# A change to a kernel

A Trainium2 kernel in raw Bass. Each change is traced through the code before it is run; then its result is given, and at the end why.

## The inputs

From the reference program:

~~~python
kernel_name = 'mk_flamingo_gated_d1_seqx_r8_89dc6f'
~~~

The reference program's inputs, by name, type and shape:

~~~text
x: float32 [8, 100, 256]
ctx_2048: float32 [8, 1444, 256]
g_xattn: float32 [1]
g_ffn: float32 [1]
L0_xattn_Wq: float32 [256, 2048]
L0_xattn_Wk: float32 [256, 2048]
L0_xattn_Wv: float32 [256, 2048]
L0_xattn_Wo: float32 [2048, 256]
L0_ffn_gate_w: float32 [64, 256]
L0_ffn_w_gate: float32 [64, 176, 256]
L0_ffn_w_up: float32 [64, 176, 256]
L0_ffn_w_down: float32 [64, 256, 176]
L0_ffn_sh_gate: float32 [352, 256]
L0_ffn_sh_up: float32 [352, 256]
L0_ffn_sh_down: float32 [256, 352]
~~~

## The kernel

This version passes the check below. Parts that the changes do not touch are left out, as marked.

~~~python
from contextlib import ExitStack
import numpy as np
import concourse.bass as bass
from concourse import mybir
ALU = mybir.AluOpType
ACT = mybir.ActivationFunctionType
AX = mybir.AxisListType
F32 = mybir.dt.float32
F16 = mybir.dt.float16
BF16 = mybir.dt.bfloat16
U32 = mybir.dt.uint32
B, S, D = 8, 100, 256
H, HD = 16, 128
KV = 1444
DC = D // 128
KC = 12
KP = -(-KV // KC)
KLAST = KV - (KC - 1) * KP
KPAD = KC * KP
Q = H * S
TILES = -(-Q // 128)
TLAST = Q - (TILES - 1) * 128
PAIRS = B // 2
EPS = 1e-5
QSCALE = float(HD) ** -0.5
PSCALE = 16384.0
F16MAX = 65504.0
E, F, FS, TOPK = 64, 176, 352, 6
NTOK = B * S
CAP = 2 * -(-NTOK * TOPK // E)
SC = 2
SP_ = CAP // SC
FP = 88
FC = F // FP
FSC = FS // FP
SHARED_DOWN = (7, 2)
SHARED_UP = (5, 6, 4)
DUMP = E * CAP
SUMP = 95
assert (NTOK + CAP) % SUMP == 0 and DUMP == 128 * SP_
RW = D + 1 + E
UN = 8
STEPS = 2 * TILES
GROUPS = [(0, 1), (2, 3), (4, 5), (6, 7), (8, 9), (10, 11, 12)]
NG = len(GROUPS)
def tile_rows(t):
    return TLAST if t % TILES == TILES - 1 else 128
def group_of(t):
    return min((t % TILES) // 2, NG - 1)
def group_width(g):
    return sum(tile_rows(t) for t in GROUPS[g])
AHEAD = 3
Q_AFTER = {n: AHEAD + n for n in range(H // 2 - AHEAD)}
AHEAD_EARLY = {26: [(0, 0)], 27: [(1, 0), (1, 1)]}
AHEAD_LATE = {26: [(0, 1)], 28: [(2, 0), (2, 1)]}
TBANKS = KC // 4
def t_fills(s):
    return [("T", s - 1, k) for k in range(TBANKS)] if 1 <= s <= STEPS else []
def q_fills(s):
    return [("q", Q_AFTER[s], c) for c in range(DC)] if s in Q_AFTER else []
def ahead_fills(s, late):
    return [("ahead", hp, c) for hp, c in (AHEAD_LATE if late else AHEAD_EARLY).get(s, [])]
FILL = {}
for _s in range(STEPS + 3):
    for _f in t_fills(_s) + q_fills(_s) + ahead_fills(_s, False) + ahead_fills(_s, True):
        FILL[_f] = len(FILL)
FILLS = len(FILL)
N_AT = {3 + n // 2: [n - n % 2, n - n % 2 + 1] for n in range(H)}
def n_fills(s, first):
    return [("N", h, 0) for h in N_AT.get(s, [])] if first else []
FIRST_FILL = {}
for _s in range(STEPS + 3):
    for _f in t_fills(_s) + q_fills(_s) + n_fills(_s, True) + ahead_fills(_s, False) + ahead_fills(_s, True):
        FIRST_FILL[_f] = len(FIRST_FILL)
assert len(FIRST_FILL) == FILLS + H and H % 2 == 0
assert FILLS % 2 == 0 and FILLS == H // 2 * DC + TBANKS * STEPS
PV = {}
for _j in range(2):
    _o = _j * TILES
    for _g in range(4):
        PV[_o + 2 * _g + 3] = (_j, _g, 0, 6)
        PV[_o + 2 * _g + 4] = (_j, _g, 6, 12)
    for _n in range(3):
        PV[_o + 11 + _n] = (_j, 4, 4 * _n, 4 * _n + 4)
    PV[_o + 14] = (_j, 5, 0, 6)
    PV[_o + 15] = (_j, 5, 6, 12)
Y_STEP = {16: 0, 28: 1}
ALL_STEPS = STEPS + 3
ROUTE_AT = {0: 16, 1: 1}
ROUTE_STAGES = 12
LINKS = {0: 2, 1: 2, 6: 4, 7: 5, 8: 2, 10: 5, 11: 7}
BATCH_LINKS = sum(LINKS.values())
def links_before(stage):
    return sum(n for at, n in LINKS.items() if at < stage)
def routing_at(step, first):
    out = []
    for j, start in ROUTE_AT.items():
        if 0 <= step - start < ROUTE_STAGES and not (j == 1 and first):
            out.append((-1 if j == 1 else 0, step - start))
    return out
XFILLS = PAIRS
assert XFILLS == 4 and H % 4 == 0
SETUP_FILLS = H + XFILLS
FIRST_FILLS = SETUP_FILLS + AHEAD * DC
LATER_FILLS = FIRST_FILLS + len(FIRST_FILL) - FILLS
assert SETUP_FILLS % 2 == 0 and AHEAD * DC % 2 == 0
def fill_number(f, i, first):
    if first:
        return FIRST_FILLS + FIRST_FILL[f], FIRST_FILL[f] % 2
    return LATER_FILLS + i * FILLS + FILL[f], FILL[f] % 2
QUADS = H // 4
PIECES = 10
def gated_cross_attention_moe(nc, x, ctx_rows, ctx_cols, wq_t, wk_t, wv_t, wo, g_xattn, g_ffn, gate_t,
                              egu_t, ed_t, sg_t, su_t, sd_t, out):
    xn_rows = nc.dram_tensor("xn_rows", [DUMP + NTOK * TOPK, RW], F32, kind="Internal").ap()
    moe_sum = [nc.dram_tensor(f"moe_sum{n}", [NTOK + CAP, D], F32, kind="Internal").ap() for n in range(2)]
    x1_rows = nc.dram_tensor("x1_rows", [B, S, D], F32, kind="Internal").ap()
    xnt_cols = nc.dram_tensor("xnt_cols", [128, DC, NTOK], F32, kind="Internal").ap()
    stack = ExitStack()
    with stack:
        def sb(where, name, shape, dt=F32):
            return where.enter_context(nc.sbuf_tensor(name, shape, dt))
        def sem(name):
            return stack.enter_context(nc.semaphore(name))
        ps = stack.enter_context(nc.psum_tensor("ps", [128, 8, 512], F32))
        scores = ps[:, 0:3, :].rearrange("p a n -> p (a n)")
        stage = ps[:, 3:5, :]
        setup_bank = ps[:, 3:7, :]
        acc = ps[:, 5:7, :]
        yps = ps[:, 7, :]
        row_ps = yps[:, D:D + DC * S]
        logit_ps = yps[:, D:D + E]
        pos_ps = yps[:, D + 2 * E:D + 3 * E]
        ident = sb(stack, "ident", [128, 128])
        gates = sb(stack, "gates", [128, 4])
        stats = sb(stack, "stats", [128, B, 6])
# ... lines 137 to 150 left out
        KS = 4
# ... lines 152 to 192 left out
        probs = sb(attn, "probs", [128, 2, KPAD])
# ... lines 194 to 211 left out
        NW = 4
# ... lines 213 to 232 left out
        s_wused, s_wn = sem("s_wused"), sem("s_wn")
        s_full, s_hi, s_free = sem("s_full"), sem("s_hi"), sem("s_free")
        s_twobanks, s_part = sem("s_twobanks"), sem("s_part")
        s_scores, s_max, s_exp, s_inv, s_norm = (sem(n) for n in ("s_scores", "s_max", "s_exp", "s_inv", "s_norm"))
        s_accfull, s_uhi, s_accfree = sem("s_accfull"), sem("s_uhi"), sem("s_accfree")
        s_yfull, s_yfree = sem("s_yfull"), sem("s_yfree")
        s_yst = [sem("s_yst0"), sem("s_yst1")]
        s_raw = [sem("s_raw0"), sem("s_raw1")]
        s_split = sem("s_split")
        s_pads, s_seen = sem("s_pads"), sem("s_seen")
        s_z, s_zero = sem("s_z"), sem("s_zero")
        s_xin = [sem("s_xin0"), sem("s_xin1")]
        s_res, s_gw, s_fw, s_xnt = sem("s_res"), sem("s_gw"), sem("s_fw"), sem("s_xnt")
        s_row, s_rowps, s_rowt, s_rowst = sem("s_row"), sem("s_rowps"), sem("s_rowt"), sem("s_rowst")
        s_logit, s_nmx, s_ex, s_pos, s_slot, s_scat = (sem(n) for n in ("s_logit", "s_nmx", "s_ex", "s_pos", "s_slot", "s_scat"))
        s_shsplit, s_lasthi = sem("s_shsplit"), sem("s_lasthi")
        s_moments, s_scale = sem("s_moments"), sem("s_scale")
        s_route = sem("s_route")
        s_dseen, s_lseen = sem("s_dseen"), sem("s_lseen")
        s_const = sem("s_const")
        s_shup, s_shact, s_shh, s_shdown, s_shout = (sem(n) for n in ("s_shup", "s_shact", "s_shh", "s_shdown", "s_shout"))
        s_we = [sem(f"s_we{n}") for n in range(4)]
        s_xe = [sem(f"s_xe{n}") for n in range(UN)]
        s_guhi, s_wdhi, s_gulo, s_wlo = sem("s_guhi"), sem("s_wdhi"), sem("s_gulo"), sem("s_wlo")
        s_xt, s_xhi, s_xlo = sem("s_xt"), sem("s_xhi"), sem("s_xlo")
        s_up, s_act, s_hid, s_hhi, s_hlo, s_down, s_eo = (sem(n) for n in ("s_up", "s_act", "s_hid", "s_hhi", "s_hlo", "s_down", "s_eo"))
        s_add = [sem("s_add0"), sem("s_add1")]
        s_back = [sem("s_back0"), sem("s_back1")]
        s_out, s_fin = sem("s_out"), sem("s_fin")
        def m_factors(n):
            if n < 2:
                return w_raw[:, n, 0], w_raw[:, n, 1]
            return wv_raw[:, 4 * n:4 * n + 4], wo_raw[:, 4 * n:4 * n + 4]
        xr = x.rearrange("b s d -> s b d")
        heads4 = lambda w, n: w[bass.ds(n * 4 * HD, 4 * HD), :].rearrange("(h p) d -> p h d", p=HD)
        block = stack.enter_context(nc.Block())
        @block.sync
        def _(sp):
# ... lines 271 to 273 left out
            def weights(n):
                for dst, w in zip(m_factors(n), (wq_t, wk_t)):
                    sp.dma_start(dst, heads4(w, n)).then_inc(s_w[n], 16)
            def context(n, fresh, pieces=range(PIECES)):
                for k in pieces:
# ... lines 279 to 281 left out
                    if k < 4:
                        c, half = k // 2, k % 2
                        sp.dma_start(dst, ctx_cols[bass.ds(n, 1), c * 128:(c + 1) * 128, half * (KV // 2):(half + 1) * (KV // 2)]
                                     .rearrange("o p n -> (o p) n")).then_inc(s_raw[k % 2], 16)
                    else:
                        c = 2 * (k - 4)
                        dst = dst[:, 0:2 * D].rearrange("p (c d) -> p c d", c=2)
                        src = ctx_rows[bass.ds(n, 1), :, :].rearrange("o n d -> (o n) d")
                        if c + 2 < KC:
                            sp.dma_start(dst[0:KP], src[c * KP:(c + 2) * KP, :].rearrange("(c p) d -> p c d", p=KP)).then_inc(s_raw[k % 2], 16)
                        else:
                            sp.dma_start(dst[0:KP, 0], src[c * KP:(c + 1) * KP, :]).then_inc(s_raw[k % 2], 16)
                            sp.dma_start(dst[0:KLAST, 1], src[(c + 1) * KP:KV, :]).then_inc(s_raw[k % 2], 16)
            weights(0)
            weights(1)
# ... lines 297 to 318 left out
                             row[0:SUMP, 0:1, 0:D].to_broadcast([SUMP, (NTOK + CAP) // SUMP, D])).then_inc(s_zero, 16)
            sp.dma_start(gate_w[:], gate_t.rearrange("(c p) e -> p c e", p=128)).then_inc(s_gw, 16)
            for j in range(2):
                sp.dma_start(x1_pair[0:S, j], x[j]).then_inc(s_xin[j], 16)
            with sp.Fori(1, PAIRS) as i:
                for j in range(2):
                    context(2 * i + j, False)
                    sp.wait_ge(s_yst[j], 16 * i)
                    sp.sem_inc(s_lseen, 1)
                    sp.wait_ge(s_row, 2 * i + j - 1)
                    sp.sem_inc(s_lseen, 1)
                    sp.dma_start(x1_pair[0:S, j], x[bass.ds(2 * i + j, 1)].rearrange("o s d -> (o s) d")).then_inc(s_xin[j], 16)
            sp.wait_ge(s_free, fill_number(("q", H // 2 - 1, DC - 1), PAIRS - 1, False)[0] + 1)
            sp.dma_start(sgu[:, 0], sg_t.rearrange("(c p) f -> p c f", p=128)).then_inc(s_fw, 16)
            sp.dma_start(sgu[:, 1], su_t.rearrange("(c p) f -> p c f", p=128)).then_inc(s_fw, 16)
            sp.dma_start(shd[:], sd_t.rearrange("(c p) d -> p c d", p=FP)).then_inc(s_fw, 16)
            sp.wait_ge(s_rowst, 16 * (B - 1))
            sp.dma_start(xnt[:, :, 0:(B - 1) * S], xnt_cols[:, :, 0:(B - 1) * S]).then_inc(s_xnt, 16)
            sp.wait_ge(s_yfree, B + 1)
            def expert_weights(e, k, fresh):
                if not fresh:
                    sp.wait_ge(s_wlo, e - NW + 1)
                one = lambda w: w[bass.ds(e, 1)]
                sp.dma_start(wgu[:, k], one(egu_t).rearrange("o p c f -> (o p) c f")).then_inc(s_we[k], 16)
                sp.dma_start(wd[:, k], one(ed_t).rearrange("o p c d -> (o p) c d")).then_inc(s_we[k], 16)
            def expert_rows(e, k, turn, adds, fresh):
                if not fresh:
                    sp.wait_ge(s_add[k % 2], adds)
                src = xn_rows[bass.ds(e * CAP, CAP), :].rearrange("(c p) d -> p c d", p=SP_)
                sp.dma_start(xe[:, k, :, 0:D + 1], src[:, :, 0:D + 1]).then_inc(s_xe[k], 16)
                sp.dma_start(xe[:, k, :, D + 1:D + 1 + UN],
                             xn_rows[bass.ds(e * CAP, CAP), bass.ds(D + 1 + turn * UN, UN)].rearrange("(c p) d -> p c d", p=SP_)).then_inc(s_xe[k], 16)
            for e in range(NW):
                expert_weights(e, e, True)
            for k in range(2):
                sp.wait_ge(s_yst[k], 16 * PAIRS)
            sp.dma_start(x1[0:S], x1_rows.rearrange("b s d -> s b d")).then_inc(s_res, 16)
            for e in range(NW, NW + 2):
# ... lines 357 to 360 left out
            for e in range(NW + 2, UN):
                expert_weights(e, e % NW, False)
            with sp.Fori(1, E // UN) as i:
                for k in range(UN):
                    expert_weights(i * UN + k, k % NW, False)
# ... lines 366 to 377 left out
        def _(pool):
            link = [0]
            def chain(ins):
                link[0] += 1
                ins.then_inc(s_pool, 1)
                pool.wait_ge(s_pool, link[0])
# ... lines 384 to 390 left out
            def split(n, j, s_base):
                for k in range(PIECES):
# ... lines 393 to 406 left out
                    for src, hi, lo in parts:
                        last = nc.gpsimd.tensor_scalar(hi, src, F16MAX, -F16MAX, ALU.min, ALU.max)
                    last.then_inc(s_pool, 1)
                    pool.wait_ge(s_pool, s_base + n * PIECES + k + 1)
                    for src, hi, lo in parts:
                        last = nc.gpsimd.tensor_tensor(lo, src, hi, ALU.subtract)
                    last.then_inc(s_split, 1)
            def scale(b, reused):
                if reused:
                    pool.wait_ge(s_scat, 16 * TOPK * (b - 1))
                    pool.sem_inc(s_seen, 1)
                pool.wait_ge(s_moments, b + 1)
                pool.sem_inc(s_seen, 1)
                nc.gpsimd.tensor_tensor(rstd[0:S, 0:1], std[0:S, 0:1], minus_half[0:S], ALU.pow).then_inc(s_scale, 1)
            def store_transposed(b):
                pool.wait_ge(s_rowt, b + 1)
                pool.sem_inc(s_seen, 1)
                pool.dma_start(xnt_cols[:, :, bass.ds(b * S, S)], row_t).then_inc(s_rowst, 16)
            def dispatch(b, j):
                pool.wait_ge(s_slot, b + 1)
                pool.sem_inc(s_seen, 1)
                for k in range(TOPK):
                    nc.gpsimd.indirect_dma_start(xn_rows[:, :], bass.IndirectOffsetOnAxis(ap=scat_u[0:S, j, k:k + 1], axis=0),
                                                 row[0:S, j], None).then_inc(s_scat, 16)
# ... lines 431 to 445 left out
            def batches(i, first):
                for j in range(2):
                    pool.wait_ge(s_yfull, 2 * i + j - 1)
                    scale(2 * i + j - 2, not first)
                    split(2 * i + j, j, s_base + 1)
                    store_transposed(2 * i + j - 2)
                    dispatch(2 * i + j - 2, j)
# ... lines 453 to 468 left out
            def add_rows(e, k, adds):
                pool.wait_ge(s_eo, e + 1)
                if adds is not None:
                    pool.wait_ge(s_add[k % 2], adds)
                pool.sem_inc(s_seen, 1)
                for h in range(SC):
                    nc.gpsimd.indirect_dma_start(moe_sum[k % 2][:, :], bass.IndirectOffsetOnAxis(ap=xe[:, k, h, D:D + 1].bitcast(U32), axis=0),
                                                 eo[:, k % 2, h, :], None, compute_op=ALU.add).then_inc(s_add[k % 2], 16)
            for e in range(UN):
                add_rows(e, e, None if e < 2 else 16 * SC * (e // 2))
            with pool.Fori(1, E // UN) as i:
                for k in range(UN):
                    add_rows(UN * i + k, k, 16 * SC * (i * (UN // 2) + k // 2))
        @block.scalar
        def _(sc):
            sc.sem_inc(s_exp, 1)
            sc.wait_ge(s_var, 1)
            nc.scalar.activation(std[0:S], rstd[0:S], ACT.Sqrt).then_inc(s_std, 1)
            sc.wait_ge(s_g, 32)
            nc.scalar.activation(gates[:, 2:4], gates[:, 0:2], ACT.Tanh).then_inc(s_tanh, 1)
            def high(n, dst, src, scale=1.0):
                sc.wait_ge(s_full, n + 1)
                nc.scalar.activation(dst, src, ACT.Copy, scale=scale).then_inc(s_hi, 1)
            with sc.Fori(0, H // 4) as i:
                for k in range(4):
                    high(4 * i + k, m_hi[:, bass.ds(4 * i + k, 1)].rearrange("p o c d -> p (o c d)"), setup_bank[:, k, :])
            for u in range(XFILLS):
                high(H + u, xt_hi[:, :, u * 2 * S:(u + 1) * 2 * S], setup_bank[:, u, 0:DC * 2 * S].rearrange("p (c t) -> p c t", c=DC))
            def q_high(n, hp, c, bank):
                high(n, q_hi[:, c, :, hp * 2 * S:(hp + 1) * 2 * S].rearrange("p j (h s) -> p j h s", h=2),
                     stage[:, bank, 0:4 * S].rearrange("p (h j s) -> p j h s", h=2, j=2))
            for hp in range(AHEAD):
                for c in range(DC):
                    q_high(SETUP_FILLS + hp * DC + c, hp, c, (hp * DC + c) % 2)
            def route(b, stage_no, dst=row_t):
                if stage_no == 2:
                    sc.wait_ge(s_rowps, b + 1)
                    if not isinstance(b, int) or 0 < b < B - 1:
                        sc.wait_ge(s_rowst, 16 * b)
                    nc.scalar.activation(dst, row_ps.rearrange("p (c t) -> p c t", c=DC), ACT.Copy).then_inc(s_rowt, 1)
                elif stage_no == 5:
                    sc.wait_ge(s_nmx, b + 1)
                    nc.scalar.activation(ex[0:S], logit_ps[0:S], ACT.Exp, bias=nmx[0:S], scale=1.0, accum_out=esum[0:S]).then_inc(s_ex, 1)
            def pair(i, first, last):
                def fill_hi(f):
                    n, bank = fill_number(f, i, first)
                    src = stage[:, bank]
                    if f[0] == "N":
                        high(n, n_hi[:, f[1]].rearrange("p c d -> p (c d)"), src)
                    elif f[0] != "T":
                        q_high(n, f[1], f[2], bank)
                    else:
                        _, t, k = f
                        m = tile_rows(t)
                        off = 128 * (t % TILES - GROUPS[group_of(t)][0])
                        high(n,
                             pt_hi[group_of(t) % 2][0:KP, 4 * k:4 * k + 4, off:off + m],
                             src[0:KP, :].rearrange("p (c q) -> p c q", c=4)[:, :, 0:m])
                for s in range(ALL_STEPS):
                    for f in t_fills(s):
                        fill_hi(f)
                    if s < STEPS:
                        m = tile_rows(s)
                        sc.wait_ge(s_max, i * STEPS + s + 1)
                        nc.scalar.activation(probs[0:m, s % 2, 0:KV], scores[0:m, 0:KV], ACT.Exp,
                                             bias=neg_max[0:m, s % 2:s % 2 + 1], scale=1.0,
                                             accum_out=row_sum[0:m, s % 2:s % 2 + 1]).then_inc(s_exp, 1)
                    for f in q_fills(s) + n_fills(s, first) + ([] if last else ahead_fills(s, False)):
                        fill_hi(f)
                    if s in PV and PV[s][3] == KC:
                        j, g, _, _ = PV[s]
                        w = group_width(g)
                        for c in range(DC):
                            sc.wait_ge(s_accfull, i * 2 * NG * DC + (j * NG + g) * DC + c + 1)
                            nc.scalar.activation(ut_hi[:, c, g * 256:g * 256 + w], acc[:, c, 0:w], ACT.Copy,
                                                 scale=1.0 / PSCALE).then_inc(s_uhi, 1)
                    for f in [] if last else ahead_fills(s, True):
                        fill_hi(f)
                    if s in Y_STEP:
                        j = Y_STEP[s]
                        sc.wait_ge(s_yfree, 2 * i + j + 2)
                        sc.dma_start(x1_rows[bass.ds(2 * i + j, 1)].rearrange("o s d -> (o s) d"), x1_pair[0:S, j]).then_inc(s_yst[j], 16)
                    for j, stage_no in routing_at(s, first):
                        route(2 * i + j, stage_no)
            pair(0, True, False)
            with sc.Fori(1, PAIRS - 1) as i:
                pair(i, False, False)
            pair(PAIRS - 1, False, True)
            def up_high(k, load, used):
                sc.wait_ge(s_we[k], load)
                if used is not None:
                    sc.wait_ge(s_up, used)
                nc.scalar.activation(wgu_hi[:, k], wgu[:, k], ACT.Copy).then_inc(s_guhi, 1)
            def down_high(k, used):
                if used is not None:
                    sc.wait_ge(s_down, used)
                nc.scalar.activation(wd_hi[:, k], wd[:, k], ACT.Copy).then_inc(s_wdhi, 1)
            def rows_high(e, k2):
                sc.wait_ge(s_xt, e + 1)
                nc.scalar.activation(xet_hi[:, k2], stage[:, k2, 0:DC * CAP].rearrange("p (c t) -> p c t", c=DC), ACT.Copy).then_inc(s_xhi, 1)
            def gate(e, k2):
                sc.wait_ge(s_up, e + 1)
                nc.scalar.activation(act[:, k2], ps[0:FP, k2, 0:FC * CAP].rearrange("p (c t) -> p c t", c=FC), ACT.Silu).then_inc(s_act, 1)
            def hidden_high(e, k2):
                sc.wait_ge(s_hid, e + 1)
                nc.scalar.activation(hid_hi[:, k2], hid[:, k2], ACT.Copy).then_inc(s_hhi, 1)
            def expert_out(e, k, adds):
                k2 = k % 2
                sc.wait_ge(s_down, e + 1)
                if adds is not None:
                    sc.wait_ge(s_add[k2], adds)
                for h in range(SC):
                    ins = nc.scalar.activation(eo[:, k2, h], (ps[0:SP_, 2], yps[0:SP_])[k2][:, h * D:(h + 1) * D], ACT.Copy,
                                               scale=xe[:, k, h, D + 1 + k:D + 2 + k])
                ins.then_inc(s_eo, 1)
            def turn(i, first, last):
                for k in range(UN):
                    e, k2 = UN * i + k, k % 2
# ... lines 587 to 597 left out
            def shared_gate(u):
                sc.wait_ge(s_shup, u + 1)
                if u >= 3:
                    sc.wait_ge(s_shh, u - 2)
                nc.scalar.activation(sh_act[:, u % 3], ps[0:FP, u % 3, 0:NTOK // 2], ACT.Silu).then_inc(s_shact, 1)
# ... lines 603 to 605 left out
            sc.wait_ge(s_rowt, B)
            nc.scalar.activation(xnt_hi[:, :, last], xnt[:, :, last], ACT.Copy).then_inc(s_lasthi, 1)
            route(B - 1, 5)
            for u in range(2, 2 * FSC):
# ... lines 610 to 622 left out
        def _(dve):
            link = [0]
            def chain(ins):
                link[0] += 1
                ins.then_inc(s_dve, 1)
                dve.wait_ge(s_dve, link[0])
# ... lines 629 to 638 left out
            def low(n, dst, src, hi):
                dve.wait_ge(s_hi, n + 1)
                nc.vector.tensor_tensor(dst, src, hi, ALU.subtract).then_inc(s_free, 1)
            for h in range(H):
                low(h, m_lo[:, h].rearrange("p c d -> p (c d)"), setup_bank[:, h % 4, :], m_hi[:, h].rearrange("p c d -> p (c d)"))
# ... lines 644 to 650 left out
            for u in range(XFILLS):
                cols = slice(u * 2 * S, (u + 1) * 2 * S)
                low(H + u, xt_lo[:, :, cols], setup_bank[:, u, 0:DC * 2 * S].rearrange("p (c t) -> p c t", c=DC), xt_hi[:, :, cols])
            nc.vector.memset(probs[:, :, KV:KPAD], 0.0).then_inc(s_pads, 1)
            dve.wait_ge(s_tanh, 1)
            def q_low(n, hp, c, bank):
                part = lambda q: q[:, c, :, hp * 2 * S:(hp + 1) * 2 * S].rearrange("p j (h s) -> p j h s", h=2)
                low(n, part(q_lo), stage[:, bank, 0:4 * S].rearrange("p (h j s) -> p j h s", h=2, j=2), part(q_hi))
# ... lines 659 to 661 left out
            def route(b, stage_no, j):
                done = [links_before(stage_no)]
                def after(semaphore, count):
                    dve.wait_ge(semaphore, count)
                    dve.sem_inc(s_dseen, 1)
                def link(ins):
                    done[0] += 1
                    ins.then_inc(s_route, 1)
                    after(s_route, b * BATCH_LINKS + done[0])
# ... lines 671 to 700 left out
                elif stage_no == 8:
                    with nc.allow_low_precision("zeros and ones"):
                        link(nc.vector.tensor_reduce(mask[0:S], hot[0:S].rearrange("p k e -> p e k"), AX.X, ALU.add))
                    link(nc.vector.scalar_tensor_tensor(out=row[0:S, j, D + 1:RW], in0=ex[0:S], scalar=wsum[0:S], in1=mask[0:S],
# ... lines 705 to 715 left out
                elif stage_no == 11:
                    link(nc.vector.tensor_scalar(over[0:S], pos[0:S], float(CAP), None, ALU.is_ge))
                    link(nc.vector.tensor_scalar(pos[0:S], pos[0:S], float(CAP - 1), None, ALU.min))
                    link(nc.vector.scalar_tensor_tensor(out=slot[0:S], in0=topf[0:S], scalar=float(CAP), in1=pos[0:S], op0=ALU.mult, op1=ALU.add))
                    link(nc.vector.tensor_tensor(scat[0:S], dump_row[0:S], slot[0:S], ALU.subtract))
                    link(nc.vector.tensor_tensor(scat[0:S], scat[0:S], over[0:S], ALU.mult))
                    link(nc.vector.tensor_tensor(scat[0:S], scat[0:S], slot[0:S], ALU.add))
                    link(nc.vector.tensor_scalar(dump_row[0:S], dump_row[0:S], float(S * TOPK), None, ALU.add))
                    nc.vector.tensor_copy(scat_u[0:S, j], scat[0:S]).then_inc(s_slot, 1)
                assert done[0] == links_before(stage_no) + LINKS.get(stage_no, 0)
            def pair(i, first, last):
                def fill_lo(f):
                    n, bank = fill_number(f, i, first)
                    src = stage[:, bank]
                    if f[0] == "N":
                        low(n, n_lo[:, f[1]].rearrange("p c d -> p (c d)"), src, n_hi[:, f[1]].rearrange("p c d -> p (c d)"))
                    elif f[0] != "T":
                        q_low(n, f[1], f[2], bank)
                    else:
                        _, t, k = f
                        m = tile_rows(t)
                        off = 128 * (t % TILES - GROUPS[group_of(t)][0])
                        part = lambda p: p[group_of(t) % 2][0:KP, 4 * k:4 * k + 4, off:off + m]
                        low(n, part(pt_lo), src[0:KP, :].rearrange("p (c q) -> p c q", c=4)[:, :, 0:m], part(pt_hi))
                for s in range(ALL_STEPS):
                    fills = t_fills(s)
                    if s < STEPS:
                        m = tile_rows(s)
                        col = slice(s % 2, s % 2 + 1)
                        dve.wait_ge(s_twobanks, i * STEPS + s + 1)
                        nc.vector.tensor_reduce(part_max[0:m, 0:1], scores[0:m, 0:1024], AX.X, ALU.max, negate=True).then_inc(s_part, 1)
                    for f in fills[:2]:
                        fill_lo(f)
                    if s < STEPS:
                        dve.wait_ge(s_scores, i * STEPS + s + 1)
                        nc.vector.tensor_reduce(part_max[0:m, 1:2], scores[0:m, 1024:KV], AX.X, ALU.max, negate=True).then_inc(s_part, 1)
                        dve.wait_ge(s_part, 2 * (i * STEPS + s + 1))
                        nc.vector.tensor_tensor(neg_max[0:m, col], part_max[0:m, 0:1], part_max[0:m, 1:2], ALU.min).then_inc(s_max, 1)
                    for f in fills[2:]:
                        fill_lo(f)
                    if s < STEPS:
                        dve.wait_ge(s_exp, i * STEPS + s + 2)
                        nc.vector.reciprocal(row_inv[0:m, col], row_sum[0:m, col]).then_inc(s_inv, 1)
                        dve.wait_ge(s_inv, i * STEPS + s + 1)
                        nc.vector.tensor_scalar(probs[0:m, s % 2, 0:KV], probs[0:m, s % 2, 0:KV], row_inv[0:m, col], PSCALE,
                                                ALU.mult, ALU.mult).then_inc(s_norm, 1)
                    for f in q_fills(s) + n_fills(s, first) + ([] if last else ahead_fills(s, False)):
                        fill_lo(f)
                    if s in PV and PV[s][3] == KC:
                        j, g, _, _ = PV[s]
                        w = group_width(g)
                        for c in range(DC):
                            dve.wait_ge(s_uhi, i * 2 * NG * DC + (j * NG + g) * DC + c + 1)
                            cols = slice(g * 256, g * 256 + w)
                            nc.vector.scalar_tensor_tensor(out=ut_lo[:, c, cols], in0=acc[:, c, 0:w], scalar=1.0 / PSCALE, in1=ut_hi[:, c, cols],
                                                           op0=ALU.mult, op1=ALU.subtract).then_inc(s_accfree, 1)
                    for f in [] if last else ahead_fills(s, True):
                        fill_lo(f)
                    if s in Y_STEP:
                        j = Y_STEP[s]
                        dve.wait_ge(s_yfull, 2 * i + j + 1)
                        dve.wait_ge(s_xin[j], 16 * (i + 1))
                        nc.vector.scalar_tensor_tensor(out=x1_pair[0:S, j], in0=yps[0:S, 0:D], scalar=gates[0:S, 2:3], in1=x1_pair[0:S, j],
                                                       op0=ALU.mult, op1=ALU.add).then_inc(s_yfree, 1)
                    for j, stage_no in routing_at(s, first):
                        route(2 * i + j, stage_no, j % 2)
# ... lines 782 to 785 left out
            def up_low(e, k):
                dve.wait_ge(s_guhi, e + 1)
                nc.vector.tensor_tensor(wgu_lo[:, k], wgu[:, k], wgu_hi[:, k], ALU.subtract).then_inc(s_gulo, 1)
            def down_low(e, k):
                dve.wait_ge(s_wdhi, e + 1)
                nc.vector.tensor_tensor(wd_lo[:, k], wd[:, k], wd_hi[:, k], ALU.subtract).then_inc(s_wlo, 1)
            def rows_low(e, k2):
                dve.wait_ge(s_xhi, e + 1)
                nc.vector.tensor_tensor(xet_lo[:, k2], stage[:, k2, 0:DC * CAP].rearrange("p (c t) -> p c t", c=DC), xet_hi[:, k2],
                                        ALU.subtract).then_inc(s_xlo, 1)
            def hidden(e, k2):
                dve.wait_ge(s_act, e + 1)
                nc.vector.tensor_tensor(hid[:, k2], act[:, k2], acc[0:FP, k2, 0:FC * CAP].rearrange("p (c t) -> p c t", c=FC),
                                        ALU.mult).then_inc(s_hid, 1)
            def hidden_low(e, k2):
                dve.wait_ge(s_hhi, e + 1)
                nc.vector.tensor_tensor(hid_lo[:, k2], hid[:, k2], hid_hi[:, k2], ALU.subtract).then_inc(s_hlo, 1)
            def shared_hidden(u):
                half, fc = divmod(u, FSC)
                dve.wait_ge(s_shact, u + 1)
                nc.vector.tensor_tensor(sh_h[:, fc, half * (NTOK // 2):(half + 1) * (NTOK // 2)], sh_act[:, u % 3],
                                        ps[0:FP, SHARED_UP[u % 3], 0:NTOK // 2], ALU.mult).then_inc(s_shh, 1)
# ... lines 808 to 823 left out
            def shared_out(b):
                dve.wait_ge(s_shdown, b + 1)
                nc.vector.scalar_tensor_tensor(out=x1[0:S, b], in0=ps[0:S, SHARED_DOWN[b % 2], 0:D], scalar=gates[0:S, 3:4],
                                               in1=x1[0:S, b], op0=ALU.mult, op1=ALU.add).then_inc(s_shout, 1)
# ... lines 828 to 835 left out
            for b in range(B // 2, B):
                shared_out(b)
                if b == B - 2:
                    rows_low(0, 0)
            def turn(i, first, last):
                for k in range(UN):
                    e, k2 = UN * i + k, k % 2
                    if not (last and k == UN - 1):
                        rows_low(e + 1, (k + 1) % 2)
                    if not (last and k >= UN - 2):
                        up_low(e + 2, (k + 2) % NW)
                    hidden(e, k2)
                    if not (last and k >= UN - 2):
                        down_low(e + 2, (k + 2) % NW)
                    hidden_low(e, k2)
            turn(0, True, False)
            with dve.Fori(1, E // UN - 1) as i:
                turn(i, False, False)
            turn(E // UN - 1, False, True)
# ... lines 855 to 858 left out
            for half in range(2):
                bs = slice(half * (B // 2), (half + 1) * (B // 2))
                nc.vector.scalar_tensor_tensor(out=result[0:S, bs], in0=back[0:S, 1, bs], scalar=gates[0:S, 3:4], in1=x1[0:S, bs],
                                               op0=ALU.mult, op1=ALU.add).then_inc(s_fin, 1)
        @block.tensor
        def _(pe):
            def take(n):
                pe.wait_ge(s_free, n - 1)
            def products(dst, pairs, first=True, last=True):
                steps = [(l, r) for lh, ll, rh, rl in pairs for l, r in ((lh, rh), (lh, rl), (ll, rh))]
                for n, (l, r) in enumerate(steps):
                    ins = nc.tensor.matmul(dst, l, r, start=first and n == 0, stop=last and n == len(steps) - 1)
                return ins
            def transposes(src, n, bank, s_done):
                for c in range(DC):
                    for j in range(2):
                        col = (c * 2 + j) * S
                        ins = nc.tensor.transpose(bank[:, col:col + S], src[0:S, 2 * n + j, c * 128:(c + 1) * 128], ident[0:S, 0:S])
                ins.then_inc(s_done, 1)
            pe.wait_ge(s_ident, 1)
            for i in range(QUADS // 2):
                for k in range(2):
                    pe.wait_ge(s_w[2 * i + k], 32)
                    for h in range(4):
                        if i or k:
                            pe.wait_ge(s_free, (2 * i + k) * 4 + h - 3)
                        first, second = m_factors(2 * i + k)
                        for c in range(DC):
                            ins = nc.tensor.matmul(setup_bank[:, h, c * D:(c + 1) * D], first[:, h, c * 128:(c + 1) * 128], second[:, h, :],
                                                   start=True, stop=True)
                        ins.then_inc(s_full, 1)
                    if i:
                        nc.tensor.transpose(yps[:, 0:128], ident[:], ident[:]).then_inc(s_wused, 1)
            for u in range(XFILLS):
                pe.wait_ge(s_xnorm, 2 * u + 2)
                pe.wait_ge(s_free, H + u - 3)
                transposes(x_norm, u, setup_bank[:, u], s_full)
            pe.wait_ge(s_pads, 1)
            def q_fill(n, bank, pair_no, hp, c):
                take(n)
                for h in range(2):
                    dst = stage[:, bank, h * 2 * S:(h + 1) * 2 * S]
                    cols = slice(c * 128, (c + 1) * 128)
                    toks = bass.ds(pair_no * 2 * S, 2 * S)
                    ins = products(dst, [(m_hi[:, 2 * hp + h, k, cols], m_lo[:, 2 * hp + h, k, cols], xt_hi[:, k, toks], xt_lo[:, k, toks])
                                         for k in range(DC)])
                ins.then_inc(s_full, 1)
            for hp in range(AHEAD):
                for c in range(DC):
                    q_fill(SETUP_FILLS + hp * DC + c, (hp * DC + c) % 2, 0, hp, c)
            def route(b, stage_no, j, rows=row_t):
                if stage_no == 2:
# ... lines 911 to 913 left out
                    for c in range(DC):
                        ins = nc.tensor.transpose(row_ps[:, c * S:(c + 1) * S], row[0:S, j, c * 128:(c + 1) * 128], ident[0:S, 0:S])
                    ins.then_inc(s_rowps, 1)
                elif stage_no == 3:
                    pe.wait_ge(s_gw, 16)
                    pe.wait_ge(s_rowt, b + 1)
                    for c in range(DC):
                        ins = nc.tensor.matmul(logit_ps[0:S], rows[:, c], gate_w[:, c, :], start=c == 0, stop=c == DC - 1)
                    ins.then_inc(s_logit, 1)
                elif stage_no == 9:
                    pe.wait_ge(s_route, b * BATCH_LINKS + links_before(9))
                    nc.tensor.matmul(pos_ps[0:S], ones[0:S, :], seen[0:S], start=True, stop=False)
                    nc.tensor.matmul(pos_ps[0:S], tri[0:S, :], mask[0:S], start=False, stop=True).then_inc(s_pos, 1)
            def pair(i, first, last):
                def fill(f):
                    kind, hp, c = f
                    n, bank = fill_number(f, i, first)
                    if kind == "T":
                        t_fill(n, bank, hp, c)
                    elif kind == "N":
                        pe.wait_ge(s_wn, 64)
                        take(n)
                        for d in range(DC):
                            ins = nc.tensor.matmul(stage[:, bank, d * D:(d + 1) * D], wv_raw[:, hp, d * 128:(d + 1) * 128], wo_raw[:, hp, :],
                                                   start=True, stop=True)
                        ins.then_inc(s_full, 1)
                    else:
                        q_fill(n, bank, i + (kind == "ahead"), hp, c)
                def t_fill(n, bank, t, k):
                    if k == 0:
                        pe.wait_ge(s_norm, i * STEPS + t + 1)
                    take(n)
                    for c in range(4):
                        ins = nc.tensor.transpose(stage[0:KP, bank, c * 128:(c + 1) * 128],
                                                  probs[:, t % 2, (4 * k + c) * KP:(4 * k + c + 1) * KP], ident[:])
                    ins.then_inc(s_full, 1)
                def weighted_sum(j, g, c0, c1):
                    w = group_width(g)
                    if c0 == 0:
                        pe.wait_ge(s_accfree, i * 2 * NG * DC + (j * NG + g) * DC + 1)
                        pe.wait_ge(s_free, fill_number(("T", j * TILES + GROUPS[g][-1], TBANKS - 1), i, first)[0] + 1)
                        if g == 0:
                            pe.wait_ge(s_split, (2 * i + j + 1) * PIECES)
                    for c in range(c0, c1):
                        for d in range(DC):
                            cols = slice(d * 128, (d + 1) * 128)
                            ins = products(acc[:, d, 0:w], [(c_hi[0:KP, j, c, cols], c_lo[0:KP, j, c, cols],
                                                             pt_hi[g % 2][0:KP, c, 0:w], pt_lo[g % 2][0:KP, c, 0:w])],
                                           first=c == 0, last=c == KC - 1)
                            if c == KC - 1:
                                ins.then_inc(s_accfull, 1)
                for s in range(ALL_STEPS):
                    fills = t_fills(s)
                    if s < STEPS:
                        j, t = divmod(s, TILES)
                        m = tile_rows(s)
                        if t == 0:
                            pe.wait_ge(s_split, (2 * i + j) * PIECES + 4)
                        hp = min(((s + 1) * 128 - 1) // (2 * S), H // 2 - 1)
                        if s == 0:
                            pe.wait_ge(s_free, FIRST_FILLS if first else LATER_FILLS + i * FILLS)
                        elif AHEAD <= hp and s < TILES:
                            pe.wait_ge(s_free, fill_number(("q", hp, DC - 1), i, first)[0] + 1)
                        pe.wait_ge(s_exp, i * STEPS + s + 1)
                        rows = slice(t * 128, t * 128 + m)
                        for n, k0 in enumerate(range(0, KV, 512)):
                            k1 = min(k0 + 512, KV)
                            ins = products(scores[0:m, k0:k1], [(q_hi[:, c, j, rows], q_lo[:, c, j, rows],
                                                                 ct_hi[:, j, c, k0:k1], ct_lo[:, j, c, k0:k1]) for c in range(DC)])
                            if n == 1:
                                ins.then_inc(s_twobanks, 1)
                                for f in fills[:2]:
                                    fill(f)
                        ins.then_inc(s_scores, 1)
                        fills = fills[2:]
                    piece = PV.get(s)
                    if piece:
                        j, g, c0, c1 = piece
                        early = fills + (ahead_fills(s, False) if not last else [])
                        if s < STEPS:
                            weighted_sum(j, g, c0, c0 + 1)
                            for f in early:
                                fill(f)
                            weighted_sum(j, g, c0 + 1, c1)
                            for f in q_fills(s) + n_fills(s, first):
                                fill(f)
                        else:
                            for k in range(c0, c1, 2):
                                weighted_sum(j, g, k, k + 2)
                                for f in early[:2 if s == STEPS else 1]:
                                    fill(f)
                                early = early[2 if s == STEPS else 1:]
                            assert not early
                            for f in [] if last else ahead_fills(s, True):
                                fill(f)
                    else:
                        for f in fills + q_fills(s) + n_fills(s, first):
                            fill(f)
                    if s in Y_STEP:
                        j = Y_STEP[s]
                        pe.wait_ge(s_accfree, i * 2 * NG * DC + (j + 1) * NG * DC + 1)
                        pe.wait_ge(s_yfree, 2 * i + j + 1)
                        ins = products(yps[0:S, 0:D], [(ut_hi[:, c, h * S:(h + 1) * S], ut_lo[:, c, h * S:(h + 1) * S],
                                                        n_hi[:, h, c, :], n_lo[:, h, c, :]) for h in range(H) for c in range(DC)])
                        ins.then_inc(s_yfull, 1)
                    for j, stage_no in routing_at(s, first):
                        route(2 * i + j, stage_no, j % 2)
            pair(0, True, False)
            with pe.Fori(1, PAIRS - 1) as i:
                pair(i, False, False)
            pair(PAIRS - 1, False, True)
            def shared_up(u):
                half, fc = divmod(u, FSC)
                toks = slice(half * (NTOK // 2), (half + 1) * (NTOK // 2))
                cols = slice(fc * FP, (fc + 1) * FP)
                if u >= 3:
                    pe.wait_ge(s_shh, u - 2)
                for n, bank in enumerate((u % 3, SHARED_UP[u % 3])):
                    ins = products(ps[0:FP, bank, 0:NTOK // 2], [(sgu_hi[:, n, c, cols], sgu_lo[:, n, c, cols], xnt_hi[:, c, toks], xnt_lo[:, c, toks])
                                                                 for c in range(DC)])
                ins.then_inc(s_shup, 1)
            def shared_down(b):
                pe.wait_ge(s_shh, (b // (B // 2) + 1) * FSC)
                if b >= 2:
                    pe.wait_ge(s_shout, b - 1)
                for fc in range(FSC):
                    ins = nc.tensor.matmul(ps[0:S, SHARED_DOWN[b % 2], 0:D], sh_h[:, fc, b * S:(b + 1) * S], shd[:, fc, :],
                                           start=fc == 0, stop=fc == FSC - 1)
                ins.then_inc(s_shdown, 1)
# ... lines 1043 to 1060 left out
            def rows_in(e, k, guard, loads):
                pe.wait_ge(s_xe[k], loads)
                if guard:
                    pe.wait_ge(s_xlo, e - 1)
                for c in range(DC):
                    for h in range(SC):
                        ins = nc.tensor.transpose(stage[:, k % 2, c * CAP + h * SP_:c * CAP + (h + 1) * SP_],
                                                  xe[:, k, h, c * 128:(c + 1) * 128], ident[0:SP_, 0:SP_])
                ins.then_inc(s_xt, 1)
            def up(e, k, guard):
                pe.wait_ge(s_wlo, e + 1)
                pe.wait_ge(s_xlo, e + 1)
                if guard:
                    pe.wait_ge(s_hid, e - 1)
                k2 = k % 2
                for which, dst in enumerate((ps[0:FP, k2], acc[0:FP, k2])):
                    for fc in range(FC):
                        cols = slice(which * F + fc * FP, which * F + (fc + 1) * FP)
                        ins = products(dst[:, fc * CAP:(fc + 1) * CAP], [(wgu_hi[:, k, c, cols], wgu_lo[:, k, c, cols],
                                                                          xet_hi[:, k2, c], xet_lo[:, k2, c]) for c in range(DC)])
                ins.then_inc(s_up, 1)
            def down(e, k, guard):
                pe.wait_ge(s_hlo, e + 1)
                if guard:
                    pe.wait_ge(s_eo, e - 1)
                k2 = k % 2
                dst = (ps[0:SP_, 2], yps[0:SP_])[k2]
                for h in range(SC):
                    slots = slice(h * SP_, (h + 1) * SP_)
                    ins = products(dst[:, h * D:(h + 1) * D], [(hid_hi[:, k2, fc, slots], hid_lo[:, k2, fc, slots],
                                                                wd_hi[:, k, fc], wd_lo[:, k, fc]) for fc in range(FC)])
                ins.then_inc(s_down, 1)
            def turn(i, first, last):
                for k in range(UN):
                    e = UN * i + k
                    if not (last and k == UN - 1):
                        rows_in(e + 1, (k + 1) % UN, not (first and k == 0), 32 * (i + 1 + (k + 1) // UN))
                    up(e, k % NW, not (first and k < 2))
                    if not (first and k == 0):
                        down(e - 1, (k - 1) % NW, not (first and k < 3))
# ... lines 1101 to 1110 left out
def kernel(**inputs):
# ... lines 1112 to 1116 left out
    def chunks(w, p):
        e, r, c = w.shape
        return w.reshape(e, r // p, p, c).transpose(0, 2, 1, 3)
    ins = {
        "x": a["x"],
        "ctx_rows": a["ctx_2048"],
        "ctx_cols": a["ctx_2048"].transpose(0, 2, 1),
        "wq_t": a["L0_xattn_Wq"].T,
        "wk_t": a["L0_xattn_Wk"].T,
# ... lines 1126 to 1138 left out
    for name, v in ins.items():
        v = _np.ascontiguousarray(v)
        arrays[f"in_{name}"] = v
        args.append(nc.dram_tensor(f"in_{name}", v.shape, _mybir.dt.from_np(v.dtype), kind="ExternalInput").ap())
    args.append(nc.dram_tensor("out_y", (8, 100, 256), _mybir.dt.float32, kind="ExternalOutput").ap())
# ... lines 1144 to 1147 left out
~~~

## The check

Each version is built for the chip and then run in the instruction-level simulator with its race detector on. The run must end, and the outputs must be finite and agree with the reference within bounds. A version can fail by a data race, a semaphore race, a deadlock, NaN or inf, wrong values, a read of memory that it has not written, or a refusal by the build. The simulator fills memory that was never written with NaN and refuses most reads of bytes that still belong to an earlier tile.

## Change 1, to the kernel above

~~~diff
--- before.py
+++ after.py
@@ -51,8 +51,8 @@
     return sum(tile_rows(t) for t in GROUPS[g])
 AHEAD = 3
 Q_AFTER = {n: AHEAD + n for n in range(H // 2 - AHEAD)}
-AHEAD_EARLY = {26: [(0, 0)], 27: [(1, 0), (1, 1)]}
-AHEAD_LATE = {26: [(0, 1)], 28: [(2, 0), (2, 1)]}
+AHEAD_EARLY = {27: [(1, 0), (1, 1)]}
+AHEAD_LATE = {25: [(0, 0)], 26: [(0, 1)], 28: [(2, 0), (2, 1)]}
 TBANKS = KC // 4
 def t_fills(s):
     return [("T", s - 1, k) for k in range(TBANKS)] if 1 <= s <= STEPS else []
@@ -73,6 +73,10 @@
     for _f in t_fills(_s) + q_fills(_s) + n_fills(_s, True) + ahead_fills(_s, False) + ahead_fills(_s, True):
         FIRST_FILL[_f] = len(FIRST_FILL)
 assert len(FIRST_FILL) == FILLS + H and H % 2 == 0
+LAST_FILL = {}
+for _s in range(STEPS + 3):
+    for _f in t_fills(_s) + q_fills(_s):
+        LAST_FILL[_f] = len(LAST_FILL)
 assert FILLS % 2 == 0 and FILLS == H // 2 * DC + TBANKS * STEPS
 PV = {}
 for _j in range(2):
@@ -104,10 +108,11 @@
 FIRST_FILLS = SETUP_FILLS + AHEAD * DC
 LATER_FILLS = FIRST_FILLS + len(FIRST_FILL) - FILLS
 assert SETUP_FILLS % 2 == 0 and AHEAD * DC % 2 == 0
-def fill_number(f, i, first):
+def fill_number(f, i, first, last):
     if first:
         return FIRST_FILLS + FIRST_FILL[f], FIRST_FILL[f] % 2
-    return LATER_FILLS + i * FILLS + FILL[f], FILL[f] % 2
+    at = (LAST_FILL if last else FILL)[f]
+    return LATER_FILLS + i * FILLS + at, at % 2
 QUADS = H // 4
 PIECES = 10
 def gated_cross_attention_moe(nc, x, ctx_rows, ctx_cols, wq_t, wk_t, wv_t, wo, g_xattn, g_ffn, gate_t,
@@ -248,7 +253,7 @@
         s_shsplit, s_lasthi = sem("s_shsplit"), sem("s_lasthi")
         s_moments, s_scale = sem("s_moments"), sem("s_scale")
         s_route = sem("s_route")
-        s_dseen, s_lseen = sem("s_dseen"), sem("s_lseen")
+        s_dseen, s_lseen, s_pseen = sem("s_dseen"), sem("s_lseen"), sem("s_pseen")
         s_const = sem("s_const")
         s_shup, s_shact, s_shh, s_shdown, s_shout = (sem(n) for n in ("s_shup", "s_shact", "s_shh", "s_shdown", "s_shout"))
         s_we = [sem(f"s_we{n}") for n in range(4)]
@@ -328,7 +333,7 @@
                     sp.wait_ge(s_row, 2 * i + j - 1)
                     sp.sem_inc(s_lseen, 1)
                     sp.dma_start(x1_pair[0:S, j], x[bass.ds(2 * i + j, 1)].rearrange("o s d -> (o s) d")).then_inc(s_xin[j], 16)
-            sp.wait_ge(s_free, fill_number(("q", H // 2 - 1, DC - 1), PAIRS - 1, False)[0] + 1)
+            sp.wait_ge(s_free, fill_number(("q", H // 2 - 1, DC - 1), PAIRS - 1, False, True)[0] + 1)
             sp.dma_start(sgu[:, 0], sg_t.rearrange("(c p) f -> p c f", p=128)).then_inc(s_fw, 16)
             sp.dma_start(sgu[:, 1], su_t.rearrange("(c p) f -> p c f", p=128)).then_inc(s_fw, 16)
             sp.dma_start(shd[:], sd_t.rearrange("(c p) d -> p c d", p=FP)).then_inc(s_fw, 16)
@@ -511,7 +516,7 @@
                     nc.scalar.activation(ex[0:S], logit_ps[0:S], ACT.Exp, bias=nmx[0:S], scale=1.0, accum_out=esum[0:S]).then_inc(s_ex, 1)
             def pair(i, first, last):
                 def fill_hi(f):
-                    n, bank = fill_number(f, i, first)
+                    n, bank = fill_number(f, i, first, last)
                     src = stage[:, bank]
                     if f[0] == "N":
                         high(n, n_hi[:, f[1]].rearrange("p c d -> p (c d)"), src)
@@ -725,7 +730,7 @@
                 assert done[0] == links_before(stage_no) + LINKS.get(stage_no, 0)
             def pair(i, first, last):
                 def fill_lo(f):
-                    n, bank = fill_number(f, i, first)
+                    n, bank = fill_number(f, i, first, last)
                     src = stage[:, bank]
                     if f[0] == "N":
                         low(n, n_lo[:, f[1]].rearrange("p c d -> p (c d)"), src, n_hi[:, f[1]].rearrange("p c d -> p (c d)"))
@@ -876,6 +881,9 @@
                         ins = nc.tensor.transpose(bank[:, col:col + S], src[0:S, 2 * n + j, c * 128:(c + 1) * 128], ident[0:S, 0:S])
                 ins.then_inc(s_done, 1)
             pe.wait_ge(s_ident, 1)
+            with pe.Fori(0, 6) as i:
+                for k in range(5):
+                    nc.tensor.transpose(yps[:, 0:128], ident[:], ident[:])
             for i in range(QUADS // 2):
                 for k in range(2):
                     pe.wait_ge(s_w[2 * i + k], 32)
@@ -927,7 +935,7 @@
             def pair(i, first, last):
                 def fill(f):
                     kind, hp, c = f
-                    n, bank = fill_number(f, i, first)
+                    n, bank = fill_number(f, i, first, last)
                     if kind == "T":
                         t_fill(n, bank, hp, c)
                     elif kind == "N":
@@ -942,16 +950,21 @@
                 def t_fill(n, bank, t, k):
                     if k == 0:
                         pe.wait_ge(s_norm, i * STEPS + t + 1)
+                        if tile_rows(t) < 128:
+                            pe.sem_inc(s_pseen, 1)
                     take(n)
+                    m = tile_rows(t)
+                    if m < 128:
+                        pe.sem_inc(s_pseen, 1)
                     for c in range(4):
-                        ins = nc.tensor.transpose(stage[0:KP, bank, c * 128:(c + 1) * 128],
-                                                  probs[:, t % 2, (4 * k + c) * KP:(4 * k + c + 1) * KP], ident[:])
+                        ins = nc.tensor.transpose(stage[0:KP, bank, c * 128:c * 128 + m],
+                                                  probs[0:m, t % 2, (4 * k + c) * KP:(4 * k + c + 1) * KP], ident[0:m, 0:m])
                     ins.then_inc(s_full, 1)
                 def weighted_sum(j, g, c0, c1):
                     w = group_width(g)
                     if c0 == 0:
                         pe.wait_ge(s_accfree, i * 2 * NG * DC + (j * NG + g) * DC + 1)
-                        pe.wait_ge(s_free, fill_number(("T", j * TILES + GROUPS[g][-1], TBANKS - 1), i, first)[0] + 1)
+                        pe.wait_ge(s_free, fill_number(("T", j * TILES + GROUPS[g][-1], TBANKS - 1), i, first, last)[0] + 1)
                         if g == 0:
                             pe.wait_ge(s_split, (2 * i + j + 1) * PIECES)
                     for c in range(c0, c1):
@@ -973,7 +986,7 @@
                         if s == 0:
                             pe.wait_ge(s_free, FIRST_FILLS if first else LATER_FILLS + i * FILLS)
                         elif AHEAD <= hp and s < TILES:
-                            pe.wait_ge(s_free, fill_number(("q", hp, DC - 1), i, first)[0] + 1)
+                            pe.wait_ge(s_free, fill_number(("q", hp, DC - 1), i, first, last)[0] + 1)
                         pe.wait_ge(s_exp, i * STEPS + s + 1)
                         rows = slice(t * 128, t * 128 + m)
                         for n, k0 in enumerate(range(0, KV, 512)):
@@ -995,7 +1008,7 @@
                             for f in early:
                                 fill(f)
                             weighted_sum(j, g, c0 + 1, c1)
-                            for f in q_fills(s) + n_fills(s, first):
+                            for f in q_fills(s) + n_fills(s, first) + ([] if last else ahead_fills(s, True)):
                                 fill(f)
                         else:
                             for k in range(c0, c1, 2):
~~~

### Trace

1. Hunks in order.
 - `AHEAD_EARLY`/`AHEAD_LATE`: fill (0,0) moves from step 26 early to step 25 late.
 - `LAST_FILL`: new numbering for the last pair, T and q fills only.
 - `fill_number` gains `last`; it sets the `s_full`/`s_hi`/`s_free` targets and the stage bank (PSUM 3 or 4).
 - `s_pseen`: one new semaphore.
 - The sync wait and the scalar, vector and tensor calls pass `last`.
 - Warm-up: 6 trips of 5 transposes of `ident` into `yps[:, 0:128]` (bank 7).
 - `t_fill`: m rows only for short tiles, plus `s_pseen` increments.
 - PE at steps below STEPS now issues late ahead fills.

2. Constants. Q=1600, TILES=13, TLAST=64, STEPS=26, KP=121, KPAD=1452. Tiles 12 and 25 have 64 rows. `FIRST_FILLS`=16+4+6=26. FILLS=16+78=94, and `FIRST_FILL` has 110 entries. LATER_FILLS=26+110-94=42. All bases are even, so bank = index%2 agrees with the absolute number's parity.

3. Numbers at the end of a pair, in FILL. Through step 25, ten q fills and 75 T fills take 0..84. (0,0) is 85; T25 has 86, 87, 88; (0,1) is 89; step 27 has 90, 91; step 28 has 92, 93. For `last`, T25 takes 85, 86, 87, 88 in all. Pair 1 starts at 42+94=136, and the first pair ended at 26+110=136. The step-0 wait `LATER_FILLS + i * FILLS` therefore still equals all earlier fills.

4. Would the last pair have a hole? (0,0) is now numbered ahead of T25, and the last pair skips it; with FILL, T25 would wait for `s_free` and `s_full` counts one too high. `at = (LAST_FILL if last else FILL)[f]` closes the hole, with `at % 2` moving the bank on all three engines together. Can a lookup meet an ahead key in `LAST_FILL`? Scalar and vector use `[] if last else ahead_fills(...)`, and PE uses the same condition in all three places, so no KeyError follows. The last pair's final count is still 88, as before, since the ahead fills formerly came after all T fills.

5. Does each engine handle step 25 in the same order? `PV[25]` = (1,4,4,8), and 25 < 26. PE issues T24,0 and T24,1 after the second score bank, finishes the scores, runs piece 4, then T24,2, pieces 5..7, and the new line's (0,0). Scalar does three T24 copies, the exp, no early fills, no accumulator evacuation (8 is not KC), then late (0,0). Vector does T24 lows, reciprocal and norm, then late (0,0). Order 82, 83, 84, 85 holds everywhere.

6. Step 26 on PE: `PV[26]` = (1,4,8,12), `early` is three T25 fills. Trip k=8 takes two, trip k=10 takes one, and `assert not early` holds. Then (0,1) follows. Step 27: three trips of one, two fills, empty. Step 28: `early` is empty, then (2,0) and (2,1). Step 24 and earlier have no late entries, so the added PE term is empty there.

7. Is there a wait cycle around (0,0)? Fill 85 takes `s_free >= n-1`, so relative fill 83 must be free; vector frees T24,1 in `fills[:2]` of step 25. Fill 86 needs 84 free, the `fills[2:]` of step 25. Fill 87 needs 85 free: vector's low at the end of step 25 waits for scalar's high there, which waits for PE's fill, already issued. T25 also needs `s_norm`, which vector posts before its (0,0) low. At step 26 scalar copies T25,0..2 before it waits for `s_accfull`; PE's pieces 8..11 and those fills need no scalar evacuation in between. Every wait looks backward in this order.

8. Does the earlier write destroy query values still in use? (0,0) writes `q_hi[:, 0, :, 0:200]` for both j. The current pair reads j=1 rows 0:200 at steps 13 and 14; step 25 reads rows 1536:1600. Scalar's copy waits for fill 85's `s_full`, and PE issues that after all these scores. The Trainium skill says matmuls start and complete in program order, so the reads are finished. `q_lo` follows through `s_hi`. The next pair's step 0 waits for the entire count. Inputs are `m_*` and `xt_*`, complete from setup, at tokens of pair i+1, never used in the last pair.

9. The other targets. `weighted_sum` with g=5 at step 27 waits for T25,2: relative 89 for middle pairs, 88 for the last; vector posts it at step 26 before its accumulator work. g=4 asks for tile 22 (`GROUPS[4][-1]`=9), untouched. The sync wait for q(7,1) is issued at step 4, before any reordering, so its number is unchanged.

10. Short transpose. For m=64, input `probs[0:64, ..., 121 columns]`, identity 64×64, output [121, 64] in columns c*128..c*128+63. K matches on both operands and the shapes match. This is the same form as `transposes`, which uses `ident[0:S, 0:S]`. Both consumers slice `[:, :, 0:m]`, so columns 64..127 are never read. pt columns run to off+m=256+64=320, which equals group 5's width. The written pads are columns KV:KPAD on all partitions. No unwritten byte enters.

11. K=64 brings a 64-row tile. The skill warns about different row tiles writing one bank. All four start at partition 0, hence share one row tile; matmuls before and after at K=100..128 overlap those rows. Bank reuse still passes through `take`. No two distinct 64-row tiles occur.

12. Overwriting `probs` two steps later: scalar's exp at s follows its highs of tile s-1, whose `s_full` comes after tile s-2's transposes in PE order. Reading fewer rows only removes accesses.

13. `s_pseen`: after the norm wait and after each short-tile `take`, PE increments it; 4 per short tile, 8 per pair, 32 in all. No printed wait names it, so no wait can be met wrongly and no count is disturbed. It adds one semaphore; the printed list is below the 256 on the core, of which some are reserved.

14. Warm-up. `pe.wait_ge(s_ident, 1)` stands directly before the loop and guards the now earlier `ident` read; the writer of `ident` is among the left-out lines. Bank 7: the setup uses `setup_bank`, banks 3..6, and PE already wrote `yps[:, 0:128]` when i=1. The new writes are same-engine, same region and in order. Printed readers of bank 7 come only after later `yps` or routing products with their own `start`. The loop variable `i` is rebound by the Python loop next. fp32 [128,128] is a legal transpose into PSUM.

15. Left-out lines (context, split, kernel, part of route and turn) could hold another `fill_number` call or bank-7 use; nothing printed indicates one, so no finding rests there.

16. Weighing: numbering, bank parity, order and shapes agree on all engines. The riskiest new access is scalar's step-25 write of `q_hi` for the next pair, closed by `sc.wait_ge(s_full, n + 1)` behind the step-25 scores. The next is the last pair's numbering, closed by `LAST_FILL`. The forecast is a pass, with residual doubt on the 64-row transposes and unseen lines.

Verdict before the run: it passes the check (chance of passing: 85 in 100).

### Result

The version passed the check.

## Why change 1 passed

A near version deadlocked:

~~~text
DeadlockException: Deadlock detected!
simulate(): machine quiescent with 17 timeline(s) still parked — deadlock:
  core 0 I-1241: parked on SemWait { wait: SyncWait { sync_type: semaphore, id: 153, ant_name: Some("s_slot"), wait_mode: sem_ge_imm, wait_value: Some(7), wait_reg: None }, receive_overhead_ns: 8 }
  core 0 I-13247: parked on SemWait { wait: SyncWait { sync_type: semaphore, id: 117, ant_name: Some("s_free"), wait_mode: sem_ge_imm, wait_value: Some(410), wait_reg: None }, receive_overhead_ns: 12 }
[cut]
~~~

From that version to this one (the hunks that bear on the fault; 2 others are left out):

~~~diff
--- before.py
+++ after.py
@@ -74,4 +74,8 @@
         FIRST_FILL[_f] = len(FIRST_FILL)
 assert len(FIRST_FILL) == FILLS + H and H % 2 == 0
+LAST_FILL = {}
+for _s in range(STEPS + 3):
+    for _f in t_fills(_s) + q_fills(_s):
+        LAST_FILL[_f] = len(LAST_FILL)
 assert FILLS % 2 == 0 and FILLS == H // 2 * DC + TBANKS * STEPS
 PV = {}
@@ -105,8 +109,9 @@
 LATER_FILLS = FIRST_FILLS + len(FIRST_FILL) - FILLS
 assert SETUP_FILLS % 2 == 0 and AHEAD * DC % 2 == 0
-def fill_number(f, i, first):
+def fill_number(f, i, first, last):
     if first:
         return FIRST_FILLS + FIRST_FILL[f], FIRST_FILL[f] % 2
-    return LATER_FILLS + i * FILLS + FILL[f], FILL[f] % 2
+    at = (LAST_FILL if last else FILL)[f]
+    return LATER_FILLS + i * FILLS + at, at % 2
 QUADS = H // 4
 PIECES = 10
@@ -512,5 +517,5 @@
             def pair(i, first, last):
                 def fill_hi(f):
-                    n, bank = fill_number(f, i, first)
+                    n, bank = fill_number(f, i, first, last)
                     src = stage[:, bank]
                     if f[0] == "N":
@@ -726,5 +731,5 @@
             def pair(i, first, last):
                 def fill_lo(f):
-                    n, bank = fill_number(f, i, first)
+                    n, bank = fill_number(f, i, first, last)
                     src = stage[:, bank]
                     if f[0] == "N":
@@ -931,5 +936,5 @@
                 def fill(f):
                     kind, hp, c = f
-                    n, bank = fill_number(f, i, first)
+                    n, bank = fill_number(f, i, first, last)
                     if kind == "T":
                         t_fill(n, bank, hp, c)
@@ -960,5 +965,5 @@
                     if c0 == 0:
                         pe.wait_ge(s_accfree, i * 2 * NG * DC + (j * NG + g) * DC + 1)
-                        pe.wait_ge(s_free, fill_number(("T", j * TILES + GROUPS[g][-1], TBANKS - 1), i, first)[0] + 1)
+                        pe.wait_ge(s_free, fill_number(("T", j * TILES + GROUPS[g][-1], TBANKS - 1), i, first, last)[0] + 1)
                         if g == 0:
                             pe.wait_ge(s_split, (2 * i + j + 1) * PIECES)
~~~

The place where it could most easily have broken is the fill numbering of the last pair. Moving `(0, 0)` to `AHEAD_LATE` step 25 puts it at `FILL` number 85, ahead of the T fills of tile 25, now 86, 87, 88. The last pair skips ahead fills, so `FILL` would leave a hole at 85. In the passing kernel the ahead fills came after those T fills, which took 85, 86, 87, so skipping them left no hole.

The near version shows the hole. For i=3 the base is 42+3*94=324, and fills up to 84 bring `s_free` to 409. T25,0 gets n=410; its `take` needs 409 and passes, and PE brings `s_full` to 410. Scalar's `sc.wait_ge(s_full, n + 1)` then needs 411, so vector never frees that fill. T25,1 (n=411) needs `s_free` 410: the printed parked wait, likely PE's. The `s_slot` wait for 7 is likely pool's `dispatch` of batch 6, whose slots vector would make at step 27.

`at = (LAST_FILL if last else FILL)[f]` numbers the last pair without the hole and takes the bank from the same number; scalar, vector and PE all pass `last`. The deciding rule comes from the code: each count must equal the fills really issued.

On a chip. No chip run of this version is shown, and a pass in the simulator leaves that open.

The trace in hindsight. The forecast was right. Step 4 decided it: it named the hole, the counts one too high and the line that closes it. One statement in step 3 is false: "T25 takes 85, 86, 87, 88 in all"; `LAST_FILL` gives T25 three fills, 85, 86, 87, and 88 is the total count of the last pair, as step 4 has it. The pass settles, for the simulator, the doubts about the 64-row transposes and the bank 7 warm-up. Step 15 rested on left-out lines and drew nothing from them; step 14 left the writer of `ident` open.

To carry over. When a fill that one loop pass skips is moved ahead of fills which that pass still issues, recount that pass's sequence numbers: every semaphore target and bank derived from the shared numbering must match the fills really issued.
